# A change to a kernel

A Trainium2 kernel in raw Bass. Each change is traced through the code before it is run; then its result is given, and at the end why.

## The inputs

The reference program's inputs, by name, type and shape:

~~~text
L0_attn_hidden_states: float32 [2, 1024, 256]
L0_attn_Wq: float32 [256, 256]
L0_attn_Wk: float32 [256, 256]
L0_attn_Wv: float32 [256, 256]
L0_attn_Wo: float32 [256, 256]
L0_attn_splat_positions: float32 [16, 8, 16]
L0_attn_splat_directions: float32 [16, 8, 16]
L0_attn_splat_log_scales: float32 [16, 8]
L0_attn_splat_log_amplitudes: float32 [16, 8]
L0_attn_directional_strength: float32 []
L0_attn_position_sensitivity: float32 []
L0_attn_gsa_strength: float32 []
L0_ffn_gate_w: float32 [256, 768]
L0_ffn_up_w: float32 [256, 768]
L0_ffn_down_w: float32 [768, 256]
L0_ffn_gate_scale: float32 [768]
L0_ffn_up_scale: float32 [768]
L0_ffn_down_scale: float32 [256]
L1_attn_memory: float32 [256, 128]
L1_attn_Wq: float32 [1024, 256]
L1_attn_Wk: float32 [1024, 128]
L1_attn_Wv: float32 [1024, 128]
L1_attn_Wo: float32 [256, 1024]
L1_attn_log_beta: float32 [8]
L1_attn_g_state: float32 [256]
L1_attn_b_state: float32 [256]
L1_attn_g_mem: float32 [128]
L1_attn_b_mem: float32 [128]
L1_ffn_ln1_w: float32 [256]
L1_ffn_ln2_w: float32 [256]
L1_ffn_kv_d_w: float32 [256, 64]
L1_ffn_q_d_w: float32 [256, 64]
L1_ffn_k_u_w: float32 [64, 128]
L1_ffn_v_u_w: float32 [64, 256]
L1_ffn_q_u_w: float32 [64, 128]
L1_ffn_rope_k_w: float32 [256, 128]
L1_ffn_rope_q_w: float32 [64, 128]
L1_ffn_o_w: float32 [256, 256]
L1_ffn_sh_gate: float32 [256, 128]
L1_ffn_sh_up: float32 [256, 128]
L1_ffn_sh_down: float32 [128, 256]
L1_ffn_r_gate: float32 [7, 256, 128]
L1_ffn_r_up: float32 [7, 256, 128]
L1_ffn_r_down: float32 [7, 128, 256]
L1_ffn_router_w: float32 [256, 7]
L1_ffn_router_b: float32 [7]
~~~

## The kernel

This version passes the check below. Parts that the changes do not touch are left out, as marked.

~~~python
from contextlib import ExitStack, contextmanager
import numpy as np
import concourse.bass as bass
from concourse import mybir
F32 = mybir.dt.float32
F32R = mybir.dt.float32r
BF16 = mybir.dt.bfloat16
U32 = mybir.dt.uint32
ALU = mybir.AluOpType
ACT = mybir.ActivationFunctionType
X_AXIS = mybir.AxisListType.X
P = 128
B, S, D = 2, 1024, 256
# ... lines 14 to 17 left out
H, HD, NS = 16, 16, 8
QT = S // P
# ... lines 20 to 26 left out
REC = 64
KROW = 96
STACK = KROW + 1
def f32(x):
    return x.bitcast(F32)
class Kernel:
# ... lines 33 to 50 left out
    def sems(self, names):
        return [self.sem(n) for n in names.split()]
    def sb(self, name, shape, dt=F32):
        self.n += 1
        return self.scopes[-1].enter_context(self.nc.sbuf_tensor(f"{name}_{self.n}", shape, dt))
    def ps(self, name, shape, dt=F32):
        self.n += 1
        n = int(np.prod(shape[1:]))
        t = self.scopes[-1].enter_context(self.nc.psum_tensor(f"{name}_{self.n}", [P, -(-n // 512) * 512], dt))
        dims = "abcd"[:len(shape) - 1]
        return t[:, 0:n].rearrange(f"p ({' '.join(dims)}) -> p {' '.join(dims)}",
                                   **dict(zip(dims, shape[1:]))) if len(dims) > 1 else t[:, 0:n]
# ... lines 63 to 73 left out
    def dve(self, e):
        pass
# ... lines 76 to 79 left out
class Steps:
    def __init__(self, sem):
        self.sem, self.n = sem, 0
    def __call__(self, instruction):
        instruction.then_inc(self.sem, 1)
        self.n += 1
        return self.n
# ... lines 87 to 91 left out
def three(wh, wl, xh, xl, chunks=DC):
# ... lines 93 to 96 left out
        k.ident = k.sb("ident", [P, P])
        k.identb = k.sb("identb", [P, P], BF16)
        k.mask_q = k.sb("mask_q", [P, P], BF16)
# ... lines 100 to 119 left out
class Moments:
# ... lines 121 to 123 left out
        self.mean, self.var, self.half = k.sb("mean", [P, n]), k.sb("var", [P, n]), k.sb("half", [P, n])
    def dve(self, e, x, step):
        st, mean, var, half = self.st, self.mean, self.var, self.half
        for t in range(self.n):
            step(e.bn_stats(st[:, t, :], x[:, t, :]))
        e.wait_ge(step.sem, step.n)
        step(e.tensor_tensor(mean[:], st[:, :, 1], st[:, :, 4], ALU.add))
        step(e.tensor_tensor(half[:], st[:, :, 1], st[:, :, 4], ALU.subtract))
        step(e.tensor_tensor(var[:], st[:, :, 2], st[:, :, 5], ALU.add))
        e.wait_ge(step.sem, step.n)
        step(e.tensor_scalar(mean[:], mean[:], 0.5, None, ALU.mult))
        step(e.tensor_tensor(half[:], half[:], half[:], ALU.mult))
        e.wait_ge(step.sem, step.n)
        step(e.tensor_scalar(half[:], half[:], 0.25, None, ALU.mult))
        e.wait_ge(step.sem, step.n)
        step(e.scalar_tensor_tensor(var[:], var[:], 1.0 / self.d, half[:], ALU.mult, ALU.add))
        e.wait_ge(step.sem, step.n)
# ... lines 141 to 144 left out
class FirstNorm(Stage):
    def __init__(self, k):
        self.k = k
        self.vals, self.xh, self.xl = k.vals, k.xh, k.xl
# ... lines 149 to 153 left out
            self.tl = [k.sb("tl", [P, DC, P], F32R) for _ in range(2)]
            self.pt = [k.ps("pt", [P, DC, P]) for _ in range(2)]
            self.pv = [k.ps("pv", [P, D]) for _ in range(2)]
        (self.loaded, self.wvh_made, self.wvl_made, self.steps, self.root_made, self.vals_clear, self.xn_made,
         self.turned, self.th_made, self.tl_made, self.copied, self.v_in, self.v_out) = k.sems(
# ... lines 159 to 165 left out
    def pe(self, e):
        k = self.k
        e.wait_ge(self.wvl_made, 1)
        for t in range(NT):
# ... lines 170 to 174 left out
            for c in range(DC):
                turn = e.transpose(self.pt[p][:, c, :], self.xn[p][:, c * P:(c + 1) * P], k.ident[:])
            turn.then_inc(self.turned, 1)
# ... lines 178 to 185 left out
    def act(self, e):
        k = self.k
        e.wait_ge(self.loaded, 48)
        e.activation(self.wvh[:], self.wv[:], ACT.Copy).then_inc(self.wvh_made, 1)
# ... lines 190 to 192 left out
        for t in range(NT):
            p = t % 2
            e.wait_ge(self.turned, t + 1)
# ... lines 196 to 198 left out
            e.activation(self.th[p][:], self.pt[p][:], ACT.Copy).then_inc(self.th_made, 1)
            e.wait_ge(self.v_in, t + 1)
            e.activation(self.vals[:, t:t + 1, :, 0:HD], self.pv[p][:].rearrange("p (o h d) -> p o h d", o=1, h=H),
                         ACT.Copy).then_inc(self.v_out, 1)
    def dve(self, e):
        k, step = self.k, Steps(self.steps)
        e.wait_ge(self.loaded, 48)
        e.wait_ge(self.wvh_made, 1)
        e.tensor_tensor(self.wvl[:], self.wv[:], f32(self.wvh[:]), ALU.subtract).then_inc(self.wvl_made, 1)
        self.m.dve(e, k.x, step)
        e.wait_ge(self.root_made, 1)
        step(e.reciprocal(self.m.var[:], self.m.var[:]))
        e.wait_ge(self.steps, step.n)
        for t in range(NT):
            p = t % 2
            if t >= 2:
                e.wait_ge(self.turned, t - 1)
            e.tensor_scalar(self.xn[p][:], k.x[:, t, :], self.m.mean[:, t:t + 1], self.m.var[:, t:t + 1],
                            ALU.subtract, ALU.mult).then_inc(self.xn_made, 1)
            e.wait_ge(self.th_made, t + 1)
            if t >= 2:
                e.wait_ge(self.copied, 2 * (t - 1))
                e.wait_ge(self.v_in, t - 1)
            e.tensor_tensor(self.tl[p][:], self.pt[p][:], f32(self.th[p][:]), ALU.subtract).then_inc(self.tl_made, 1)
    def pool(self, e):
        k = self.k
        e.memset(self.vals[:], 0.0).then_inc(self.vals_clear, 1)
        e.wait_ge(self.vals_clear, 1)
        e.memset(self.vals[:, :, :, HD:HD + 1], 1.0).then_inc(self.vals_clear, 1)
# ... lines 228 to 233 left out
class BlendWeights(Stage):
    def __init__(self, k):
# ... lines 236 to 238 left out
        self.loaded, self.exp_made, self.steps = k.sems("loaded exp_made steps")
# ... lines 240 to 242 left out
    def act(self, e):
        e.wait_ge(self.loaded, 16)
        e.activation(self.b[:, 0:1], self.sc[:, 4:5], ACT.Exp, scale=-1.0).then_inc(self.exp_made, 1)
    def dve(self, e):
        b, step = self.b, Steps(self.steps)
        e.wait_ge(self.exp_made, 1)
        step(e.tensor_scalar(b[:, 0:1], b[:, 0:1], 1.0, None, ALU.add))
        e.wait_ge(self.steps, step.n)
        step(e.reciprocal(b[:, 0:1], b[:, 0:1]))
        e.wait_ge(self.steps, step.n)
        step(e.tensor_scalar(b[:, 0:1], b[:, 0:1], 0.15, 0.03, ALU.mult, ALU.min))
        e.wait_ge(self.steps, step.n)
        step(e.tensor_scalar(b[:, 1:2], b[:, 0:1], -1.0, 1.0, ALU.mult, ALU.add))
        e.wait_ge(self.steps, step.n)
        for n in range(2):
            step(e.tensor_copy(self.k.blend[:, n], b[:, n:n + 1].unsqueeze(2).to_broadcast([P, 4, 2])))
class QueriesAndKeys(Stage):
    def __init__(self, k):
# ... lines 261 to 274 left out
        (self.loaded, self.wh_made, self.wl_made, self.exps_made, self.steps, self.norm_made, self.dims_in,
         self.raw_made, self.lo_made, self.hi_made, self.gauss_in, self.dir_in, self.g_made, self.t_made,
         self.f_steps) = k.sems(
# ... lines 278 to 281 left out
    def sp(self, e):
# ... lines 283 to 286 left out
        for i in range(NB):
            cols = slice((i % 2) * 512, (i % 2) * 512 + 512)
            for s, scratch in ((0, k.rec_q), (1, k.rec_k)):
                for c in range(DC):
                    e.wait_ge(self.lo_made, 4 * i + 2 * s + c + 1)
                    for r, t in ((0, self.hi), (HD, self.lo)):
                        h0 = (i // 2) * H + c * 8
                        e.dma_start(scratch[h0:h0 + 8, r:r + HD, cols], f32(t[s][c][:])).then_inc(self.sent[2 * s + c], 16)
# ... lines 295 to 326 left out
    def act(self, e):
# ... lines 328 to 331 left out
        e.activation(self.wh[:], self.w[:], ACT.Copy).then_inc(self.wh_made, 1)
# ... lines 333 to 337 left out
        for i in range(NB):
            for s in range(2):
                n = 2 * i + s
                for c in range(DC):
# ... lines 342 to 347 left out
                    e.activation(self.raw[s][c][:], self.dims[s][c][:], ACT.Copy).then_inc(self.raw_made, 1)
# ... lines 349 to 355 left out
    def dve(self, e):
# ... lines 357 to 363 left out
        for a, b, o in ((self.ph, self.ph, pp), (self.dh, self.dh, dd), (self.ph, self.dh, pd)):
            step(e.tensor_tensor(self.tmp[:], a[:], b[:], ALU.mult))
            e.wait_ge(self.steps, step.n)
            step(e.tensor_reduce(o, self.tmp[:], X_AXIS, ALU.add))
# ... lines 368 to 372 left out
        step(e.reciprocal(inv_n, dd))
# ... lines 374 to 378 left out
        f = Steps(self.f_steps)
        for i in range(NB):
            for s in range(2):
                n, scale = 2 * i + s, (HD ** -0.5, 1.0)[s]
# ... lines 383 to 409 left out
class SwiGLUWeights(Stage):
    def __init__(self, k):
# ... lines 412 to 415 left out
        with k.scope():
            self.raw = [k.sb("raw", [P, DC * F0]) for _ in range(3)]
            self.unit = k.sb("unit", [P, DC * F0])
        self.loaded, self.steps = k.sems("loaded steps")
# ... lines 420 to 424 left out
    def dve(self, e):
        unit, step = self.unit, Steps(self.steps)
        e.wait_ge(self.loaded, 96)
        for w, out in zip(self.raw, (self.gw, self.uw, self.dw)):
            out = out[:].rearrange("p c f -> p (c f)")
            if step.n:
                e.wait_ge(self.steps, step.n)
            step(e.tensor_scalar(unit[:].bitcast(U32), w[:].bitcast(U32), 0x7F800000, None, ALU.bitwise_and))
            e.wait_ge(self.steps, step.n)
            step(e.tensor_scalar(unit[:], unit[:], 2.0 ** -6, 1.5 * 2.0 ** 20, ALU.max, ALU.mult))
            e.wait_ge(self.steps, step.n)
            step(e.tensor_tensor(w[:], w[:], unit[:], ALU.add))
            e.wait_ge(self.steps, step.n)
            step(e.tensor_tensor(w[:], w[:], unit[:], ALU.subtract))
            e.wait_ge(self.steps, step.n)
            step(e.scalar_tensor_tensor(unit[:], w[:], -1.0, w[:], ALU.mult, ALU.max))
            e.wait_ge(self.steps, step.n)
            step(e.tensor_scalar(unit[:], unit[:], 448.0, 3.0e38, ALU.is_gt, ALU.mult))
            e.wait_ge(self.steps, step.n)
            step(e.scalar_tensor_tensor(out, unit[:], 3.0e38, w[:], ALU.mult, ALU.add))
class SwiGLU(Stage):
    def __init__(self, k, w):
# ... lines 447 to 449 left out
        with k.scope():
            self.pg, self.pu = [k.ps("pg", [P, 512]) for _ in range(2)], [k.ps("pu", [P, 512]) for _ in range(2)]
            self.py = [k.ps("py", [P, D]) for _ in range(2)]
# ... lines 453 to 455 left out
        self.gate_in, self.up_in, self.silu_made, self.fused, self.down_in, self.scaled, self.added = k.sems(
# ... lines 457 to 483 left out
            e.activation(self.sg[b][:], self.pg[b][:], ACT.Silu, scale=self.gs[:, f:f + 1]).then_inc(self.silu_made, 1)
    def dve(self, e):
        k = self.k
        for i in range(NB):
            for f in range(FC):
                b, m = f % 2, i * FC + f
                e.wait_ge(self.silu_made, m + 1)
                e.wait_ge(self.up_in, m + 1)
                if i:
                    e.wait_ge(self.down_in, 4 * i)
                e.scalar_tensor_tensor(self.fz[:, f, :], self.pu[b][:], self.us[:, f:f + 1], self.sg[b][:],
                                       ALU.mult, ALU.mult).then_inc(self.fused, 1)
            for t in range(4):
                b, n = t % 2, 4 * i + t
                e.wait_ge(self.down_in, n + 1)
                if n >= 2:
                    e.wait_ge(self.added, n - 1)
                e.tensor_tensor(self.y[b][:], self.py[b][:], self.dsc[:], ALU.mult).then_inc(self.scaled, 1)
                e.wait_ge(self.scaled, n + 1)
                e.tensor_tensor(k.x[:, n, :], k.x[:, n, :], self.y[b][:], ALU.add).then_inc(self.added, 1)
class AttentionTiles:
    def __init__(self, k, kinds):
        self.kinds, self.nk = kinds, len(kinds)
# ... lines 507 to 519 stand in the diff
        self.weighed = [k.sb("weighed", [P, 512]) for _ in range(2)]
# ... lines 521 to 533 stand in the diff
            for n in range(2):
                e.tensor_copy(t.wts[:, :, 2 * n:2 * n + 2], k.blend[:, n]).then_inc(self.wts_made, 1)
        for p in range(3):
            for tile in t.ks[p]:
                e.memset(f32(tile[:]), 1.0).then_inc(self.ones_made, 1)
class Attention(Stage):
# ... lines 540 to 584 stand in the diff
        q0 = max(512 * half, j * P)
        return 512 * (half + 1) - q0, j * P >= 512 * half
    def chunk(self, t, c):
        return min(512, (t + 1) * P - c), (t + 1) * P - c <= 512
# ... lines 589 to 595 stand in the diff
            if what == "load":
                p = g % 3
# ... lines 598 to 655 stand in the diff
                width, diag = self.width(arg)
                unit = len(self.blocks) * g + arg
                e.wait_ge(self.exp_made, 4 * (unit + 1))
                if diag:
# ... lines 660 to 691 stand in the diff
                if unit >= 4:
                    e.wait_ge(self.summed, unit - 3)
# ... lines 694 to 728 stand in the diff
                    rec(e.tensor_tensor(tl.rec[:], tl.rec[:], tl.wts[:], ALU.mult))
                    e.wait_ge(self.rec_steps, rec.n)
                    out = tl.tmp[turns % 2][:]
# ... lines 732 to 738 stand in the diff
        turns = 0
        for what, g, w, arg in self.units:
            if what == "scores" and w == 3:
                width, diag = self.width(arg)
                if diag:
                    unit = n * g + arg
                    block = tl.probs[unit % 4][:, :, 512 - width:512 - width + P]
                    e.wait_ge(self.exp_made, 4 * (unit + 1))
                    e.affine_select(out=block, in_=block, compare_op=ALU.is_ge, fill=0.0, base=0,
# ... lines 748 to 754 stand in the diff
                turns += 1
class OutputProjection(Stage):
    def __init__(self, k, weight, into):
        self.k, self.weight, self.into = k, weight, into
        self.heads = k.heads
        with k.scope():
            self.w = k.sb("wo", [P, DC, D])
            self.o = [k.sb("o", [P, D]) for _ in range(4)]
            self.ot = [k.sb("ot", [P, DC, P]) for _ in range(4)]
            self.pt, self.py = [k.ps("pt", [P, DC, P]) for _ in range(4)], [k.ps("py", [P, D]) for _ in range(4)]
        self.loaded, self.o_made, self.turned, self.ot_made, self.y_in, self.added = k.sems(
            "loaded o_made turned ot_made y_in added")
    def sp(self, e):
        e.dma_start(self.w[:], self.k.ins[self.weight]).then_inc(self.loaded, 16)
        e.wait_ge(self.loaded, 16)
    def pe(self, e):
        k = self.k
        e.wait_ge(self.loaded, 16)
        for t in range(NT):
            p = t % 4
            e.wait_ge(self.o_made, t + 1)
            if t >= 4:
                e.wait_ge(self.ot_made, t - 3)
            for c in range(DC):
                turn = e.transpose(self.pt[p][:, c, :], self.o[p][:, c * P:(c + 1) * P], k.ident[:])
            turn.then_inc(self.turned, 1)
# ... lines 781 to 784 left out
    def act(self, e):
        for t in range(NT):
            p = t % 4
            e.wait_ge(self.turned, t + 1)
            if t >= 4:
                e.wait_ge(self.y_in, t - 3)
            e.activation(self.ot[p][:], self.pt[p][:], ACT.Copy).then_inc(self.ot_made, 1)
    def dve(self, e):
        for t in range(NT):
            e.wait_ge(self.y_in, t + 1)
            e.tensor_tensor(self.into[:, t, :], self.into[:, t, :], self.py[t % 4][:], ALU.add).then_inc(self.added, 1)
    def pool(self, e):
        for t in range(NT):
            if t >= 4:
                e.wait_ge(self.turned, t - 3)
            e.tensor_copy(self.o[t % 4][:].rearrange("p (h d) -> p h d", h=H),
                          self.heads[:, t // QT * H:(t // QT + 1) * H, t % QT, :]).then_inc(self.o_made, 1)
class HopfieldWeights(Stage):
    def __init__(self, k):
        self.k = k
        with k.scope():
# ... lines 806 to 813 left out
            self.pt = k.ps("pt", [P, NM])
            self.kt, self.vt = [k.sb("kt", [P, NM]) for _ in range(2)], [k.sb("vt", [P, NM]) for _ in range(2)]
            self.pk, self.pv = k.ps("pk", [P, NM]), k.ps("pv", [P, NM])
            self.pa = [k.ps("pa", [P, 2, D]) for _ in range(3)]
        (self.loaded, self.steps, self.roots, self.beta_made, self.beta_halved, self.mem_turned, self.mt_made, self.k_in,
         self.v_in, self.kt_made, self.vt_made, self.folded, self.a_out, self.c_out) = k.sems(
# ... lines 820 to 830 left out
    def pe(self, e):
# ... lines 832 to 834 left out
        for m in range(MC):
            turn = e.transpose(self.pt[:, m * P:(m + 1) * P], self.mn[:, m, :], k.ident[:])
        turn.then_inc(self.mem_turned, 1)
        e.wait_ge(self.mt_made, 1)
        for h in range(HH):
# ... lines 840 to 850 left out
            for n, (lhsT, rhs) in enumerate(((self.wq[:, h], self.kt[b][:]), (self.vt[b], self.kt[b][:]),
# ... lines 852 to 855 left out
    def act(self, e):
# ... lines 857 to 867 left out
        for h in range(HH):
# ... lines 869 to 872 left out
            e.activation(self.kt[b][:], self.pk[:], ACT.Copy, scale=self.beta[:, h:h + 1]).then_inc(self.kt_made, 1)
            e.wait_ge(self.folded, h + 1)
            e.activation(k.to_scores[:, h], self.pa[0][:], ACT.Copy).then_inc(self.a_out, 1)
            e.activation(k.again[:, h], self.pa[1][:], ACT.Copy).then_inc(self.a_out, 1)
    def dve(self, e):
        k, step = self.k, Steps(self.steps)
        self.mx.dve(e, k.x, step)
        e.wait_ge(self.roots, 1)
        step(e.reciprocal(self.mx.var[:], self.mx.var[:]))
# ... lines 882 to 894 left out
        for n, root in enumerate((k.hop_scale, k.rms)):
            e.wait_ge(self.roots, n + 2)
            step(e.reciprocal(root[:], root[:]))
# ... lines 898 to 902 left out
        step(e.reciprocal(self.mm.var[:], self.mm.var[:]))
# ... lines 904 to 917 left out
class Hopfield(Stage):
# ... lines 919 to 921 left out
    def __init__(self, k):
# ... lines 923 to 939 left out
            self.pss = [k.ps("pss", [P, 4, NM]) for _ in range(2)]
            self.pt = [k.ps("pt", [P, 4, P]) for _ in range(2)]
            self.pz = [k.ps("pz", [P, D]) for _ in range(2)]
        (self.loaded, self.consts, self.tau_made, self.xn_made, self.state_in, self.xt_made, self.scored, self.s_made, self.top_made,
         self.ra_made, self.rp_made, self.ra_read, self.rp_read, self.ad_made, self.aa_made, self.turned, self.wt_made,
         self.y_in, self.y_out, self.math) = k.sems(
# ... lines 946 to 964 left out
    def pe(self, e):
        k = self.k
        def turn(g, q):
# ... lines 968 to 979 left out
            x.then_inc(self.turned, 1)
        def scores(g, i, half):
# ... lines 982 to 984 left out
            if step:
                e.wait_ge(self.wt_made, 8 * (g - 4) + 4 * i + 2 * half + 2)
# ... lines 987 to 993 left out
            x.then_inc(self.scored, 1)
# ... lines 995 to 1031 left out
    def act(self, e):
# ... lines 1033 to 1046 left out
        def square(g, q):
            n = 8 * g + q
            e.wait_ge(self.turned, n + 1)
            e.activation(self.view(g, q).rearrange("p h n -> p (h n)"), self.pt[n % 2][:].rearrange("p a t -> p (a t)"),
                         ACT.Square).then_inc(self.wt_made, 1)
        def scores(g, i, half):
            n = 4 * g + 2 * i + half
            e.wait_ge(self.scored, n + 1)
            e.activation(self.sw[g % 4][:, i, 4 * half:4 * half + 4, :], self.pss[n % 2][:], ACT.Copy).then_inc(self.s_made, 1)
        def above(g, q):
            c = g % 4
            e.wait_ge(self.neg_made[c], 4 * (g // 4) + 4)
            if g:
                e.wait_ge(self.turned, 8 * (g - 1) + q + 1)
# ... lines 1061 to 1149 left out
    def newton(self, e, g, r, step, read_a, read_p):
        c = g % 4
        st = self.st[c][r % 2][:].rearrange("p q (h s) -> p (q h) s", h=2)
        old = self.st[c][1 - r % 2][:].rearrange("p q (h s) -> p (q h) s", h=2)
        m, m_old, z, z_old = st[:, :, 1], old[:, :, 1], self.z[c][r % 2][:], self.z[c][1 - r % 2][:]
        neg, tau, m2, root, rec, move, inv2, w, y = (t[c][:] for t in (
# ... lines 1156 to 1160 left out
        at = step.n
        yield
        e.wait_ge(self.math, at)
        step(e.tensor_tensor(m2, m, m, ALU.mult))
        at = step.n
        yield
        e.wait_ge(self.math, at)
        x = e.scalar_tensor_tensor(z, m2, 256.0, st[:, :, 2], ALU.mult, ALU.add)
        if r == 0:
            x.then_inc(self.asked[c], 1)
            step(e.reciprocal(rec, m))
            at = step.n
# ... lines 1173 to 1178 left out
        else:
            step(x)
            at = step.n
# ... lines 1182 to 1184 left out
            e.wait_ge(self.math, at)
            step(e.tensor_tensor(y, z_old, z, ALU.subtract))
            at = step.n
            e.wait_ge(self.math, at_w)
            step(e.tensor_tensor(w, w, move, ALU.mult))
            at = step.n
            yield
            e.wait_ge(self.math, at)
            step(e.scalar_tensor_tensor(y, w, -2.0 / 3.0, y, ALU.mult, ALU.add))
            at = step.n
            yield
            e.wait_ge(self.math, at)
            step(e.scalar_tensor_tensor(y, z, -1.0, y, ALU.add, ALU.mult))
            at = step.n
            yield
            e.wait_ge(self.math, at)
            step(e.tensor_tensor(y, y, inv2, ALU.mult))
            at = step.n
            yield
            e.wait_ge(self.math, at)
            step(e.scalar_tensor_tensor(y, y, -3.0, m2, ALU.mult, ALU.add))
            at = step.n
            yield
            e.wait_ge(self.math, at)
# ... lines 1209 to 1212 left out
            at = step.n
            yield
            e.wait_ge(self.math, at)
            step(e.reciprocal(rec, rec))
            at = step.n
            yield
            e.wait_ge(self.math, at)
            step(e.scalar_tensor_tensor(move, z, -1.0, rec, ALU.add, ALU.mult))
        at = step.n
        yield
        e.wait_ge(self.math, at)
        x = e.scalar_tensor_tensor(neg, move, -1.0 / NM, neg, ALU.mult, ALU.add)
        if r < 2:
# ... lines 1226 to 1228 left out
            at = step.n
            yield
            e.wait_ge(self.math, at)
            step(e.tensor_tensor(inv2, move, move, ALU.mult))
            at = step.n
            yield
            e.wait_ge(self.math, at)
# ... lines 1236 to 1238 left out
    def dve(self, e):
# ... lines 1240 to 1266 left out
        def state(g, i):
            n = self.tile(g, i)
            e.wait_ge(self.state_in, n + 1)
            if g >= 12:
                e.wait_ge(self.scored, 4 * (g - 11))
# ... lines 1272 to 1279 left out
        def above(g, q):
            c = g % 4
            e.wait_ge(self.neg_made[c], 4 * (g // 4) + 4)
            if g:
                e.wait_ge(self.turned, 8 * (g - 1) + q + 1)
# ... lines 1285 to 1324 left out
class NormalisedTranspose:
    def __init__(self, k, src, scale_col, features):
        self.k, self.src, self.scale_col, self.features = k, src, scale_col, features
# ... lines 1328 to 1331 left out
        self.xn_made, self.turned, self.th_made, self.tl_made = k.sems("xn_made turned th_made tl_made")
    def pe(self, e):
        for t in range(NT):
# ... lines 1335 to 1339 left out
            x.then_inc(self.turned, 1)
    def act(self, e):
        for t in range(NT):
            e.wait_ge(self.turned, t + 1)
# ... lines 1344 to 1346 left out
    def dve(self, e):
        k = self.k
        for i in range(NT // 4):
            for t in range(4 * i, 4 * i + 4):
                if t >= 4:
                    e.wait_ge(self.turned, t - 3)
                e.tensor_scalar(self.xn[t % 4][:], self.src[:, t, :], self.scale_col[:, t:t + 1], None,
                                ALU.mult).then_inc(self.xn_made, 1)
            for t in range(4 * i, 4 * i + 4):
                e.wait_ge(self.th_made, DC * (t + 1))
                for c in range(DC):
                    e.scalar_tensor_tensor(self.xl[:, c, t * P:(t + 1) * P], self.pt[t % 4][:, c, :],
                                           self.features[:, c:c + 1], f32(self.xh[:, c, t * P:(t + 1) * P]),
                                           ALU.mult, ALU.subtract).then_inc(self.tl_made, 1)
class LatentProjections(Stage):
    def __init__(self, k):
        self.k = k
        self.vals, self.xh, self.xl = k.vals, k.xh, k.xl
# ... lines 1365 to 1379 left out
        (self.loaded, self.hi_made, self.lo_made, self.vals_clear, self.down, self.dh_made, self.dl_made, self.a_in,
         self.b_in, self.ta_made, self.tb_made, self.summed, self.oh_made, self.ol_made, self.v_in, self.v_out) = k.sems(
# ... lines 1382 to 1384 left out
    def sp(self, e):
        k = self.k
        for n, src, _ in self.names:
            e.dma_start(self.raw[n][:], k.ins[src]).then_inc(self.loaded, 16)
        for tile, src in ((self.cos, "rope_cos"), (self.sin, "rope_sin"), (self.ln1, "ln1_w")):
            e.dma_start(tile[:], k.ins[src]).then_inc(self.loaded, 16)
# ... lines 1391 to 1432 left out
    def act(self, e):
        k = self.k
        e.wait_ge(self.loaded, 160)
        for n, _, _ in self.names:
            e.activation(self.hi[n][:], self.raw[n][:], ACT.Copy).then_inc(self.hi_made, 1)
        self.norm.act(e)
        e.wait_ge(self.vals_clear, 2)
        for i in range(NB):
# ... lines 1441 to 1444 left out
            e.activation(self.dh[:], self.pd[:], ACT.Copy).then_inc(self.dh_made, 1)
            for t in range(4 * i, 4 * i + 4):
                e.wait_ge(self.v_in, t + 1)
                e.activation(self.vals[:, t:t + 1, :, 0:HD], self.pv[t % 2][:].rearrange("p (o h d) -> p o h d", o=1, h=H),
                             ACT.Copy).then_inc(self.v_out, 1)
    def dve(self, e):
        k = self.k
        e.wait_ge(self.loaded, 160)
        for m, (n, _, _) in enumerate(self.names):
            e.wait_ge(self.hi_made, m + 1)
            e.tensor_tensor(self.lo[n][:], self.raw[n][:], f32(self.hi[n][:]), ALU.subtract).then_inc(self.lo_made, 1)
        self.norm.dve(e)
        e.memset(self.vals[:], 0.0).then_inc(self.vals_clear, 1)
        e.wait_ge(self.vals_clear, 1)
        e.memset(self.vals[:, :, :, HD:HD + 1], 1.0).then_inc(self.vals_clear, 1)
        for i in range(NB):
            x = slice(i * 512, i * 512 + 512)
            e.wait_ge(self.dh_made, i + 1)
            if i:
                e.wait_ge(self.b_in, 4 * i)
                e.wait_ge(self.v_in, 4 * i)
            e.tensor_tensor(self.dl[:], self.pd[:], f32(self.dh[:]), ALU.subtract).then_inc(self.dl_made, 1)
            for n in range(4):
                b, m, scale = n % 2, 4 * i + n, HD ** -0.5 if n < 2 else 1.0
                e.wait_ge(self.a_in, m + 1)
                e.wait_ge(self.b_in, m + 1)
                if m >= 2:
                    e.wait_ge(self.ol_made, m - 1)
                    e.wait_ge(self.sent[b], 32 * (m // 2))
                e.tensor_tensor(self.ta[b][:], self.pa[b][:], self.cos[:, x], ALU.mult).then_inc(self.ta_made, 1)
                e.tensor_tensor(self.tb[b][:], self.pb[b][:], self.sin[:, x], ALU.mult).then_inc(self.tb_made, 1)
                e.wait_ge(self.ta_made, m + 1)
                e.wait_ge(self.tb_made, m + 1)
                e.tensor_tensor(self.ta[b][:], self.ta[b][:], self.tb[b][:], ALU.add).then_inc(self.summed, 1)
                e.wait_ge(self.summed, m + 1)
                e.tensor_scalar(self.th[b][:], self.ta[b][:], scale, None, ALU.mult).then_inc(self.oh_made, 1)
                e.wait_ge(self.oh_made, m + 1)
                e.scalar_tensor_tensor(self.tl[b][:], self.ta[b][:], scale, f32(self.th[b][:]), ALU.mult,
                                       ALU.subtract).then_inc(self.ol_made, 1)
class Experts(Stage):
# ... lines 1485 to 1495 left out
            self.probs, self.top = k.sb("probs", [P, NT, 8]), k.sb("top", [P, NT, 8])
            self.wts, self.picked = k.sb("wts", [P, NT, 8]), k.sb("picked", [P, NT, 8])
# ... lines 1498 to 1504 left out
            self.py = [k.ps("py", [P, D]) for _ in range(4)]
# ... lines 1506 to 1568 left out
    def route(self, e, step):
        probs, top, wts, picked, total = self.probs, self.top, self.wts, self.picked, self.total
# ... lines 1571 to 1668 left out
def stages(k):
    first = k.used()
    k.rec_q = k.nc.dram_tensor("rec_q", [B * H, REC, S], F32, kind="Internal").ap()
    k.rec_k = k.nc.dram_tensor("rec_k", [B * H, REC, S], F32, kind="Internal").ap()
# ... lines 1673 to 1675 left out
    with k.scope():
        k.vals = k.sb("vals", [P, NT, H, 32])
# ... lines 1678 to 1683 left out
        with k.scope():
            tiles = AttentionTiles(k, ["gsa", "std"])
# ... lines 1686 to 1693 left out
    with k.scope():
        k.vals = k.sb("vals", [P, NT, H, 32])
# ... lines 1696 to 1699 left out
        with k.scope():
            tiles = AttentionTiles(k, ["std"])
# ... lines 1702 to 1742 left out
def layout(a):
    f = {n: np.asarray(v, np.float32) if np.ndim(v) == 0 else np.asarray(v) for n, v in a.items()}
    def rows(w):
# ... lines 1746 to 1820 left out
~~~

## The check

Each version is built for the chip and then run in the instruction-level simulator with its race detector on. The run must end, and the outputs must be finite and agree with the reference within bounds. A version can fail by a data race, a semaphore race, a deadlock, NaN or inf, wrong values, a read of memory that it has not written, or a refusal by the build. The simulator fills memory that was never written with NaN and refuses most reads of bytes that still belong to an earlier tile. The race detector takes semaphore waits and drains, with what follows from them, as order. Queue order serves between TensorE's matmuls and transposes, except in the row-tile case below; on another engine it does not order a compute instruction's write after an earlier compute instruction's read, whatever the distance. It also counts as data races, when nothing orders them, two engines on one PSUM bank and 32-partition quadrant, reads included; two matmuls from different row tiles of one tiling mode into one bank and quadrant; and two Pool instructions in which different Q7 cores both read or both write the same 16 partitions, the cores being counted from each operand's start partition. A wait on an engine's compute instruction covers its earlier compute instructions. Most reads of SBUF or PSUM bytes last written under another tensor's name are refused, padding included.

## Change 1, to the kernel above

~~~diff
--- before.py
+++ after.py
@@ -507,13 +507,11 @@
         self.heads = 4 // self.nk
         self.groups = B * H // self.heads
         if "gsa" in kinds:
-            self.of = [(0, 0, 0, KROW), (1, 1, 0, KROW), (0, 2, 0, 48), (1, 2, 64, 48)]
-            self.tiles = 3
+            self.of = [(0, 0, 0, KROW), (1, 1, 0, KROW), (0, 0, 0, 48), (1, 1, 0, 48)]
         else:
-            self.of = [(n, n // 2, 64 * (n % 2), 48) for n in range(4)]
-            self.tiles = 2
-        self.qs = [[k.sb("queries", [P, S], F32R) for _ in range(self.tiles)] for _ in range(3)]
-        self.ks = [[k.sb("keys", [P, S], F32R) for _ in range(self.tiles)] for _ in range(3)]
+            self.of = [(n, n // 2, 48 * (n % 2), 48) for n in range(4)]
+        self.qs = [[k.sb("queries", [P, S], F32R) for _ in range(4)] for _ in range(3)]
+        self.ks = [[k.sb("keys", [P, S], F32R) for _ in range(2)] for _ in range(3)]
         self.negmax = [k.sb("negmax", [P, 2, 4, QT]) for _ in range(2)]
         self.rows = [k.sb("rows", [4 * QT, P], F32R) for _ in range(2)]
         self.probs = [k.sb("probs", [P, 4, 512]) for _ in range(4)]
@@ -521,13 +519,19 @@
         self.rec = k.sb("rec", [P, 4, 4])
         self.tmp = [k.sb("tmp", [P, 4, 4, HD]) for _ in range(2)]
         self.wts = k.sb("wts", [P, 4, 4])
-        self.px = [k.ps("px", [P, 512]) for _ in range(3)]
+        self.px = [k.ps("px", [P, 2, 512]) for _ in range(2)]
         self.pss = [k.ps("pss", [P, 512]) for _ in range(3)]
-        self.po, self.pr = k.ps("po", [P, 512]), k.ps("pr", [P, 512])
+        self.po = k.ps("po", [P, 512])
 class AttentionClear(Stage):
     def __init__(self, k, t):
         self.k, self.t = k, t
-        self.ones_made, self.wts_made = k.sems("ones_made wts_made")
+        self.ones_made, self.cleared, self.wts_made = k.sems("ones_made cleared wts_made")
+    def dve(self, e):
+        t = self.t
+        for p in range(3):
+            for q, (_, _, _, rows) in zip(t.qs[p], t.of):
+                if rows < KROW:
+                    e.memset(f32(q[:]), 0.0).then_inc(self.cleared, 1)
     def pool(self, e):
         k, t = self.k, self.t
         if t.nk == 2:
@@ -540,45 +544,56 @@
     def __init__(self, k, t):
         self.k, self.t = k, t
         self.vals, self.heads = k.vals, k.heads
-        (self.x_in, self.x_read, self.max_whole, self.max_turned, self.max_rows, self.row_sent, self.scored,
-         self.exp_made, self.cut, self.summed, self.po_read, self.turned, self.rec_steps, self.normed,
-         self.head_out) = k.sems(
-            "x_in x_read max_whole max_turned max_rows row_sent scored exp_made cut summed po_read turned rec_steps "
-            "normed head_out")
+        (self.x_in, self.x_read, self.max_whole, self.row_sent, self.scored, self.exp_made, self.cut, self.summed,
+         self.po_read, self.rec_steps, self.head_out) = k.sems(
+            "x_in x_read max_whole row_sent scored exp_made cut summed po_read rec_steps head_out")
         self.loaded = [k.sem("loaded") for _ in range(3)]
         self.blocks = [(half, j) for half in range(2) for j in range(4 * (half + 1))]
         self.units = list(self.schedule())
+    def maxima(self, g):
+        return [("max", g, pair, (t, c)) for t in range(QT) for c in range(0, (t + 1) * P, 512) for pair in (0, 2)]
     def schedule(self):
         groups, n = self.t.groups, len(self.blocks)
-        def maxima(g):
-            for pair in (0, 2):
-                for t in range(QT):
-                    for c in range(0, (t + 1) * P, 512):
-                        for w in (pair, pair + 1):
-                            yield "max", g, w, (t, c)
-            yield "rows", g, None, None
+        columns = 4 * sum(self.width(i)[0] for i in range(n))
+        before_rows = 4 * sum(self.width(i)[0] for i in range(n - 2))
         yield "load", 0, None, None
         yield "load", 1, None, None
-        yield from maxima(0)
+        yield from self.maxima(0)
+        yield "rows", 0, None, None
         for g in range(groups):
-            ahead = maxima(g + 1) if g + 1 < groups else iter(())
+            ahead = self.maxima(g + 1) if g + 1 < groups else []
+            done = scored = 0
             for i in range(n):
                 for w in range(4):
                     yield "scores", g, w, i
-                    yield from [u for u in [next(ahead, None)] if u]
-                if i == 1 and g + 2 < groups:
-                    yield "load", g + 2, None, None
-                old = (g, i - 2) if i >= 2 else (g - 1, n + i - 2)
-                if old[0] >= 0:
-                    yield "values", old[0], None, old[1]
-                yield from [u for u in [next(ahead, None)] if u]
+                    scored += self.width(i)[0]
+                    while ahead and done * before_rows < scored * columns:
+                        done += 2 * self.chunk(*ahead[0][3])[0]
+                        yield ahead.pop(0)
+                    if w == 0 and i == 6:
+                        yield "drain", g, None, 0
+                    if w == 0 and i == 2 and g:
+                        yield "drain", g - 1, None, 1
+                if i == 1:
+                    if g:
+                        yield "values", g - 1, None, n - 2
+                        yield "values", g - 1, None, n - 1
+                    if g + 2 < groups:
+                        yield "load", g + 2, None, None
+                elif i % 2:
+                    yield "values", g, None, i - 3
+                    yield "values", g, None, i - 2
                 if i == 6:
                     yield "turn", g, None, 0
                 if i == 2 and g:
                     yield "turn", g - 1, None, 1
-            yield from ahead
-        for i in (n - 2, n - 1):
-            yield "values", groups - 1, None, i
+                if i == n - 3 and g + 1 < groups:
+                    yield from ahead
+                    ahead = []
+                    yield "rows", g + 1, None, None
+        yield "values", groups - 1, None, n - 2
+        yield "values", groups - 1, None, n - 1
+        yield "drain", groups - 1, None, 1
         yield "turn", groups - 1, None, 1
     def width(self, i):
         half, j = self.blocks[i]
@@ -589,7 +604,7 @@
     def head(self, g, w):
         return self.t.heads * g + self.t.of[w][0]
     def parts(self):
-        return sum(8 if rows == KROW else 4 for _, _, _, rows in self.t.of)
+        return 16 if self.t.nk == 1 else 24
     def sp(self, e):
         k, tl = self.k, self.t
         for what, g, _, _ in self.units:
@@ -598,58 +613,62 @@
                 if g >= 3:
                     e.wait_ge(self.scored, 48 * (g - 2))
                 for w, (_, tile, at, rows) in enumerate(tl.of):
-                    u = self.head(g, w)
-                    parts = [(tl.qs, 0, k.rec_q, 0, 32), (tl.qs, 32, k.rec_q, 0, 16),
-                             (tl.ks, 0, k.rec_k, 0, 16), (tl.ks, 16, k.rec_k, 0, 32)]
+                    u, q, keys = self.head(g, w), tl.qs[p][w], tl.ks[p][tile]
+                    parts = [(q, 0, k.rec_q, 0, 32), (q, 32, k.rec_q, 0, 16)]
+                    if w < 2 or tl.nk == 1:
+                        parts += [(keys, 0, k.rec_k, 0, 16), (keys, 16, k.rec_k, 0, 32)]
                     if rows == KROW:
-                        parts += [(tl.qs, 48, k.rec_q, 32, 64), (tl.qs, 80, k.rec_q, 32, 48),
-                                  (tl.ks, 48, k.rec_k, 32, 48), (tl.ks, 64, k.rec_k, 32, 64)]
+                        parts += [(q, 48, k.rec_q, 32, 64), (q, 80, k.rec_q, 32, 48),
+                                  (keys, 48, k.rec_k, 32, 48), (keys, 64, k.rec_k, 32, 64)]
                     for t, r, src, a, b in parts:
-                        e.dma_start(f32(t[p][tile][at + r:at + r + b - a, :]), src[u, a:b, :]).then_inc(self.loaded[p], 16)
+                        e.dma_start(f32(t[at + r:at + r + b - a, :]), src[u, a:b, :]).then_inc(self.loaded[p], 16)
             elif what == "rows":
-                e.wait_ge(self.max_rows, g + 1)
-                for w, (_, tile, at, rows) in enumerate(tl.of):
-                    row = f32(tl.qs[g % 3][tile][at + rows:at + rows + 1, :]).rearrange("r (t q) -> r t q", t=QT)
+                e.wait_ge(self.x_read, self.places(g, "rows", None))
+                for w in range(4):
+                    row = f32(tl.qs[g % 3][w][KROW:KROW + 1, :]).rearrange("r (t q) -> r t q", t=QT)
                     e.dma_start(row, f32(tl.rows[g % 2][w * QT:(w + 1) * QT, :])).then_inc(self.row_sent, 16)
         for p in range(3):
             e.wait_ge(self.loaded[p], 16 * self.parts() * len(range(p, tl.groups, 3)))
         e.wait_ge(self.row_sent, 64 * tl.groups)
+    def places(self, g, what, arg):
+        at = self.units.index((what, g, None, arg))
+        return sum(u[0] in ("max", "rows", "turn") for u in self.units[:at + 1])
     def pe(self, e):
         k, tl = self.k, self.t
-        chunks, scores, rows, turns = 0, 0, 0, 0
+        places, scores = 0, 0
         for what, g, w, arg in self.units:
             p = g % 3
+            px = tl.px[places % 2]
+            if what in ("max", "rows", "turn"):
+                places += 1
             if what == "max":
-                _, tile, at, n = tl.of[w]
                 t, c = arg
                 width, diag = self.chunk(t, c)
-                px = tl.px[chunks % 3]
                 e.wait_ge(self.loaded[p], 16 * self.parts() * (g // 3 + 1))
-                if chunks >= 3:
-                    e.wait_ge(self.x_read, chunks - 2)
-                x = e.matmul(px[:, 0:width], tl.qs[p][tile][at:at + n, t * P:(t + 1) * P],
-                             tl.ks[p][tile][at:at + n, c:c + width], start=True, stop=not diag)
-                if diag:
-                    x = e.matmul(px[:, width - P:width], k.identb[:], k.mask_q[:], start=False, stop=True)
+                if places > 2:
+                    e.wait_ge(self.x_read, places - 2)
+                for n in range(2):
+                    keys = tl.ks[p][tl.of[w + n][1]]
+                    x = e.matmul(px[:, n, 0:width], tl.qs[p][w + n][0:KROW, t * P:(t + 1) * P],
+                                 keys[0:KROW, c:c + width], start=True, stop=not diag)
+                    if diag:
+                        x = e.matmul(px[:, n, width - P:width], k.identb[:], k.mask_q[:], start=False, stop=True)
                 x.then_inc(self.x_in, 1)
-                chunks += 1
             elif what == "rows":
                 e.wait_ge(self.max_whole, g + 1)
-                if turns:
-                    e.wait_ge(self.normed, turns)
-                e.matmul(tl.pr[0:4 * QT, 0:P], tl.negmax[g % 2][:, 0].rearrange("p w t -> p (w t)"), k.ident[:],
-                         start=True, stop=True).then_inc(self.max_turned, 1)
-                rows += 1
+                e.wait_ge(self.x_read, places - 1)
+                e.matmul(px[0:4 * QT, 0, 0:P], tl.negmax[g % 2][:, 0].rearrange("p w t -> p (w t)"), k.ident[:],
+                         start=True, stop=True).then_inc(self.x_in, 1)
             elif what == "scores":
-                _, tile, at, n = tl.of[w]
+                keys = tl.ks[p][tl.of[w][1]]
                 half, j = self.blocks[arg]
                 width, _ = self.width(arg)
                 q1 = 512 * (half + 1)
                 e.wait_ge(self.row_sent, 64 * (g + 1))
                 if scores >= 3:
                     e.wait_ge(self.exp_made, scores - 2)
-                e.matmul(tl.pss[scores % 3][:, 512 - width:512], tl.ks[p][tile][at:at + n + 1, j * P:(j + 1) * P],
-                         tl.qs[p][tile][at:at + n + 1, q1 - width:q1], start=True, stop=True).then_inc(self.scored, 1)
+                e.matmul(tl.pss[scores % 3][:, 512 - width:512], keys[0:KROW + 1, j * P:(j + 1) * P],
+                         tl.qs[p][w][0:KROW + 1, q1 - width:q1], start=True, stop=True).then_inc(self.scored, 1)
                 scores += 1
             elif what == "values":
                 half, j = self.blocks[arg]
@@ -660,32 +679,24 @@
                     e.wait_ge(self.cut, self.cuts(g, arg))
                 if j == 0 and 2 * g + half:
                     e.wait_ge(self.po_read, 2 * g + half)
-                for w in range(4):
-                    u = self.head(g, w)
-                    x = e.matmul(tl.po[32 * w:32 * w + 32, 512 - width:512], self.vals[:, u // H * QT + j, u % H, :],
-                                 tl.probs[unit % 4][:, w, 512 - width:512], start=j == 0, stop=j == 4 * half + 3)
+                for n in range(4):
+                    u = self.head(g, n)
+                    x = e.matmul(tl.po[32 * n:32 * n + 32, 512 - width:512], self.vals[:, u // H * QT + j, u % H, :],
+                                 tl.probs[unit % 4][:, n, 512 - width:512], start=j == 0, stop=j == 4 * half + 3)
                 x.then_inc(self.summed, 1)
             elif what == "turn":
                 e.wait_ge(self.po_read, 2 * g + arg + 1)
-                e.wait_ge(self.max_rows, rows)
-                if turns:
-                    e.wait_ge(self.normed, turns)
+                e.wait_ge(self.x_read, places - 2)
                 for t in range(4):
-                    x = e.transpose(tl.pr[:, t * P:(t + 1) * P], tl.weighed[arg][:, t * P:(t + 1) * P], k.ident[:])
-                x.then_inc(self.turned, 1)
-                turns += 1
+                    x = e.transpose(px[:, 0, t * P:(t + 1) * P], tl.weighed[arg][:, t * P:(t + 1) * P], k.ident[:])
+                x.then_inc(self.x_in, 1)
     def cuts(self, g, i):
         return 8 * g + sum(self.width(n)[1] for n in range(i + 1))
     def act(self, e):
         tl, n = self.t, len(self.blocks)
-        scores, turns = 0, 0
+        scores = 0
         for what, g, w, arg in self.units:
-            if what == "rows":
-                e.wait_ge(self.max_turned, g + 1)
-                if g >= 2:
-                    e.wait_ge(self.row_sent, 64 * (g - 1))
-                e.activation(tl.rows[g % 2][:], tl.pr[0:4 * QT, 0:P], ACT.Copy).then_inc(self.max_rows, 1)
-            elif what == "scores":
+            if what == "scores":
                 width, _ = self.width(arg)
                 unit = n * g + arg
                 e.wait_ge(self.scored, scores + 1)
@@ -694,35 +705,38 @@
                 e.activation(tl.probs[unit % 4][:, w, 512 - width:512], tl.pss[scores % 3][:, 512 - width:512],
                              ACT.Exp).then_inc(self.exp_made, 1)
                 scores += 1
-            elif what == "values" and arg in (3, n - 1):
-                half = arg // 4 // 2
-                e.wait_ge(self.summed, n * g + arg + 1)
+            elif what == "drain":
+                e.wait_ge(self.summed, n * g + 4 * (2 * arg + 1))
                 if g:
-                    e.wait_ge(self.turned, 2 * (g - 1) + half + 1)
-                e.activation(tl.weighed[half][:], tl.po[:], ACT.Copy).then_inc(self.po_read, 1)
+                    e.wait_ge(self.x_in, self.places(g - 1, "turn", arg))
+                e.activation(tl.weighed[arg][:], tl.po[:], ACT.Copy).then_inc(self.po_read, 1)
     def dve(self, e):
         tl = self.t
-        chunks, turns, rec = 0, 0, Steps(self.rec_steps)
+        places, turns, rec = 0, 0, Steps(self.rec_steps)
         for what, g, w, arg in self.units:
+            px = tl.px[places % 2]
+            if what in ("max", "rows", "turn"):
+                places += 1
             if what == "max":
                 t, c = arg
                 width, _ = self.chunk(t, c)
-                if g >= 2:
-                    e.wait_ge(self.max_turned, g - 1)
-                e.wait_ge(self.x_in, chunks + 1)
-                e.tensor_reduce(tl.negmax[g % 2][:, c // 512, w, t:t + 1], tl.px[chunks % 3][:, 0:width], X_AXIS, ALU.max,
+                e.wait_ge(self.x_in, places)
+                e.tensor_reduce(tl.negmax[g % 2][:, c // 512, w:w + 2, t], px[:, :, 0:width], X_AXIS, ALU.max,
                                 negate=True).then_inc(self.x_read, 1)
-                chunks += 1
             elif what == "rows":
                 most = tl.negmax[g % 2]
-                e.wait_ge(self.x_read, chunks)
+                e.wait_ge(self.x_read, places - 1)
                 e.tensor_tensor(most[:, 0, :, 4:QT], most[:, 0, :, 4:QT], most[:, 1, :, 4:QT],
                                 ALU.min).then_inc(self.max_whole, 1)
+                e.wait_ge(self.x_in, places)
+                if g >= 2:
+                    e.wait_ge(self.row_sent, 64 * (g - 1))
+                e.tensor_copy(tl.rows[g % 2][:], px[0:4 * QT, 0, 0:P]).then_inc(self.x_read, 1)
             elif what == "turn":
-                e.wait_ge(self.turned, turns + 1)
+                e.wait_ge(self.x_in, places)
                 if turns >= 2 and tl.nk == 2:
                     e.wait_ge(self.head_out, turns - 1)
-                ov = tl.pr[:].rearrange("p (t w d) -> p t w d", t=4, w=4)
+                ov = px[:, 0, :].rearrange("p (t w d) -> p t w d", t=4, w=4)
                 rec(e.reciprocal(tl.rec[:], ov[:, :, :, HD]))
                 e.wait_ge(self.rec_steps, rec.n)
                 if tl.nk == 2:
@@ -732,7 +746,7 @@
                 else:
                     out = self.heads[:, 4 * g:4 * g + 4, 4 * arg:4 * arg + 4, :].rearrange("p w t d -> p t w d")
                 e.tensor_tensor(out, ov[:, :, :, 0:HD], tl.rec[:].unsqueeze(3).to_broadcast([P, 4, 4, HD]),
-                                ALU.mult).then_inc(self.normed, 1)
+                                ALU.mult).then_inc(self.x_read, 1)
                 turns += 1
     def pool(self, e):
         tl, n = self.t, len(self.blocks)
@@ -748,7 +762,7 @@
                                     pattern=[[0, 4], [1, P]], channel_multiplier=-1).then_inc(self.cut, 1)
             elif what == "turn":
                 if tl.nk == 2:
-                    e.wait_ge(self.normed, turns + 1)
+                    e.wait_ge(self.x_read, self.places(g, "turn", arg))
                     tmp = tl.tmp[turns % 2]
                     out = self.heads[:, 2 * g:2 * g + 2, 4 * arg:4 * arg + 4, :].rearrange("p w t d -> p t w d")
                     e.tensor_tensor(out, tmp[:, :, 0:2, :], tmp[:, :, 2:4, :], ALU.add).then_inc(self.head_out, 1)
~~~

### Trace

1. The diff, in order.
- `AttentionTiles`: `of` is rewritten, `tiles` is dropped, `qs` becomes 4 tiles per slot and `ks` 2. PSUM `px` becomes two [P,2,512] tiles, and `pr` is dropped.
- `AttentionClear`: a new `dve` zeroes the query tiles whose `rows` is 48, on a new semaphore `cleared`.
- `Attention.__init__`: `max_turned`, `max_rows`, `turned` and `normed` go, and `x_in`/`x_read` cover all three users of `px`.
- `schedule`: paired maxima, paced by columns; values in pairs; new "drain" units.
- `parts()`: now a constant, 16 or 24.
- `sp`: the DMA list per head changes, and "rows" waits on `x_read`. `places()` is new.
- `pe`, `act`, `dve`, `pool`: "max", "rows" and "turn" share `px[places % 2]`. The rows copy moves from ACT to DVE. The po copy moves to "drain".

2. PSUM space. `px` takes 2 x 2 banks, `pss` 3 and `po` 1, which is 8 of 8. Before it was 3 + 3 + 2 = 8. Each matmul writes `px[:, n, 0:width]` with width at most 512, so it stays in one bank. It fits.

3. SBUF space. With "gsa", before: 9 + 9 tiles of 4 KiB; now 12 + 6, the same 72 KiB. With only "std": 6 + 6 before, now 12 + 6, so 24 KiB more. The second scope's other tenants are partly left out, so no total can be formed. The first scope holds the same 72 KiB and builds.

4. Operand contents. Does the 96-row contraction give the right scores? With nk == 2, `qs[p][2]` gets rows 0..47 from DMA and zero in 48..95 from `e.memset(f32(q[:]), 0.0)`. Keys 0 and 1 hold 96 loaded rows, and the zeros cancel the extra ones. With nk == 1, head 1 goes to rows 48..95 of its own query tile and of key tile 0, and rows 0..47 of the query are zero. Row 96 of the keys stays 1.0 from Pool's `e.memset(f32(tile[:]), 1.0)`, and row 96 of every query tile is written by the rows DMA before the scores wait on `row_sent` ends. All rows read have a writer. How the clear stage is fenced from `Attention` stands in left-out lines.

5. The ring of `px`. Place N, counted from 1, uses buffer (N-1) % 2, and its previous user is N-2. PE waits `x_read >= places - 2` after the increment: for N = 3 it waits 1, for N = 4 it waits 2. DVE gives one `x_read` per place: the reduce, the rows copy, or the last product of a turn. PE gives one `x_in` per place. The DVE read of both banks follows `x_in >= places`. This ordering closes, PE write against DVE read included.

6. `negmax`. Group 2 rewrites `negmax[0]`. The DVE's earlier read in rows(0) is a write-after-read on one engine. It is ordered by `max_whole`, then the PE matmul's `x_in`, which the DVE waits. The output `negmax[g % 2][:, c // 512, w:w + 2, t]` is [P,2], matching `px[:, :, 0:width]` reduced over its last axis.

7. Values and drains. Unit 4's exp waits `summed >= 1`, and values 0 is issued after scores of i = 3. Unit 6 needs values 2, issued after i = 5. Unit n+2 needs values n-2, issued at i = 1 of the next group. Drain (g,0) waits 12g + 4, after i = 5. Drain (g,1) waits 12g + 12, reached at i = 1 of g+1. The turns at i = 6 and i = 2 come after their drains. No wait there points forward.

8. The load counts. The PE's first "max" waits `e.wait_ge(self.loaded[p], 16 * self.parts() * (g // 3 + 1))`. Does the SP's new list still produce that many DMAs?
- nk == 1: every w has 2 query entries, and `w < 2 or tl.nk == 1` adds 2 key entries. `rows` is 48, so nothing more is added. 4 x 4 = 16, and `parts()` returns 16. This agrees.
- nk == 2, w = 0: 2 query, 2 key, then `rows == KROW` adds 4, which is 8. w = 1: 8.
- nk == 2, w = 2: 2 query entries. `w < 2 or tl.nk == 1` is false, and `rows` is 48, so the list stays at 2. w = 3: 2.
- The sum is 8 + 8 + 2 + 2 = 20, whereas `return 16 if self.t.nk == 1 else 24` gives 24.

The old 24 was 8 + 8 + 4 + 4. The two standard heads now share keys with the gsa heads and no longer load them, so four DMAs are gone and the constant did not follow.

9. Following the count. For g = 0, p = 0, PE waits `loaded[0] >= 16 * 24 * 1 = 384`. Each DMA adds 16, as the Trainium skill's page on DMA says of its completion count, so load 0 gives 320. Load 1 goes to `loaded[1]`. The next increment of `loaded[0]` would be load 3, issued at i == 1 of group 1 behind `e.wait_ge(self.scored, 48 * (g - 2))`, which is 48. `scored` comes only from PE score matmuls, after PE's first max.

SP gets no further than rows(0) anyway: it waits `x_read` for place 25 (24 max units plus rows). `x_read` comes from DVE, which waits `x_in >= 1` from PE. PE stands at 320 of 384. ACT waits `scored`, Pool waits `exp_made`. The ring is closed with nobody able to move.

10. Is this configuration used? `tiles = AttentionTiles(k, ["gsa", "std"])` has nk = 2 and is the first attention in `stages`. The left-out lines there cannot add an increment to this stage's own `loaded` semaphores without touching `Attention.sp`, which the printed kernel and the diff together show whole.

11. Rest, briefly. `rows` is written by the DVE with `row_sent >= 64 * (g - 1)` for g >= 2, which covers group g-2. The tuples looked up in `places` match those yielded, with w = None. `weighed` is guarded by `x_in` of the previous group's turn. Nothing else here stops the run earlier.

12. Weighing. The shortfall of 64 on `loaded[0]` occurs on every schedule at the PE's first instruction of the first attention. A build refusal over space in the second scope is possible, but nothing printed supports it. The forecast is a hang: PE waits for 24 loads where 20 are issued.

Verdict before the run: it deadlocks (chance of passing: 2 in 100).

### Result

The version deadlocked.

~~~text
DeadlockException: Deadlock detected!
simulate(): machine quiescent with 57 timeline(s) still parked — deadlock:
  core 0 I-13735: parked on SemWait { wait: SyncWait { sync_type: semaphore, id: 155, ant_name: Some("scored_197"), wait_mode: sem_ge_imm, wait_value: Some(1), wait_reg: None }, receive_overhead_ns: 8 }
  core 0 I-21095: parked on SemWait { wait: SyncWait { sync_type: semaphore, id: 151, ant_name: Some("x_in_193"), wait_mode: sem_ge_imm, wait_value: Some(1), wait_reg: None }, receive_overhead_ns: 7 }
[cut]
~~~

## Trying a fix

Steps 8 and 9 found it: PE wants 384 where 20 DMAs give 320, leaving `x_in_193` and `scored_197` parked below 1. `parts()` must return 20. Separately, for `["std"]`, the last group's adjacent turns rewrite `tl.rec` with its earlier read unordered; DVE therefore waits `x_read` at `places - 1`.

~~~diff
--- before.py
+++ after.py
@@ -605,5 +605,5 @@
         return self.t.heads * g + self.t.of[w][0]
     def parts(self):
-        return 16 if self.t.nk == 1 else 24
+        return 16 if self.t.nk == 1 else 20
     def sp(self, e):
         k, tl = self.k, self.t
@@ -735,4 +735,5 @@
             elif what == "turn":
                 e.wait_ge(self.x_in, places)
+                e.wait_ge(self.x_read, places - 1)
                 if turns >= 2 and tl.nk == 2:
                     e.wait_ge(self.head_out, turns - 1)
~~~

With 20, load 0 reaches exactly the 320 that PE awaits, and SP's final waits match too. The added wait names only `x_read` increments of earlier DVE instructions, so it cannot block for good, and it orders the old read of `tl.rec` before `reciprocal`. The remaining risk is a hidden fault in the new schedule. Passing is likely. Chance of passing: 84 in 100.

The patched version passed the check.

The run confirms that the patched version passes in the simulator, the second scope's larger tiles included; it was not run on a chip. The count 20 cures the hang. The added wait closes the ordering gap by the code, but no run tested that hunk alone. It also holds turns that follow maxima, and the gsa-plus-std turns, which Pool's cuts already order; there it is more order than `tl.rec` needs.

## Why change 1 failed

The deciding rule is arithmetic in the code, together with the +16 per completed DMA in the Trainium skill's DMA page: a threshold must not be above what the DMAs issued without it can bring, and a wait that is to cover all of them must not be below it. Before the change `parts()` computed the count as 8 or 4 per entry of `of`, from the same `rows == KROW` test that lengthened the DMA list, so the two moved together.

The second fault's rule is the check's: DVE queue order does not order a write after an earlier read. Before the change PE waited `normed` for the previous turn, which ordered the next `reciprocal` after that turn's last product. With `x_read >= places - 2` this is lost where two turns are adjacent places, and with only "std" Pool takes no part in a turn that could order them.

A chip would hang as well, since no increment can supply the missing 64; not run.

The trace in hindsight. The forecast was right, and steps 8 and 9 decided it; both hold when recounted. Step 11's brief rest missed a second fault behind the hang. In the last group no maxima stand between the turns, so with only "std" the single `tl.rec` is rewritten without order after the previous product's read. With "gsa" Pool waits `x_read` in its turn before the next diagonal's `cut`, which PE's values await, so the order is kept there. No printed run shows that race. The result confirms the hang; it also settles step 3's doubt about space in the second scope, since this version was built and reached the simulator. Step 4 left the fence after the clear stage to left-out lines, and step 10 rested partly on left-out lines of `stages`; neither carried the verdict.

To carry over. When a change drops or shares loads under a semaphore whose threshold comes from a hand-written count, count the DMAs issued for each configuration and head, and compare the sum with that constant. When it drops a wait, check also what that wait ordered besides the buffer it names.
